# A change to a kernel

A Trainium2 kernel in raw Bass. Each change is traced through the code before it is run; then its result is given, and at the end why.

## The inputs

From the reference program:

~~~python
kernel_name = 'mk_cond_seq_d4_seqx_r8_cfd7d5'
~~~

The reference program's inputs, by name, type and shape:

~~~text
x: float32 [16, 128, 128]
condB_dt: float32 [16]
itok_B_34_63: int32 [16]
fside_Bx16xSxS_0: float32 [16, 16, 128, 128]
condB_gatescore: float32 [16]
condB_safetyscore: float32 [16]
mask_Bx1xSxS_bk0: bool [16, 1, 128, 128]
L0_cond_A_grid: float32 [2, 128, 128]
L0_cond_B_grid: float32 [3, 128, 128]
L1_cond_W_ada: float32 [128, 256]
L1_cond_b_ada: float32 [256]
L1_cond_Wq: float32 [128, 128]
L1_cond_bq: float32 [128]
L1_cond_Wk: float32 [128, 128]
L1_cond_bk: float32 [128]
L1_cond_Wv: float32 [128, 128]
L1_cond_bv: float32 [128]
L1_cond_Wo: float32 [128, 128]
L1_cond_bo: float32 [128]
L1_cond_W1: float32 [128, 512]
L1_cond_b1: float32 [512]
L1_cond_W2: float32 [512, 128]
L1_cond_b2: float32 [128]
L1_cond_g2: float32 [128]
L1_cond_beta2: float32 [128]
L2_cond_Wq: float32 [128, 128]
L2_cond_bq: float32 [128]
L2_cond_Wk: float32 [128, 128]
L2_cond_bk: float32 [128]
L2_cond_Wv: float32 [128, 128]
L2_cond_bv: float32 [128]
L2_cond_Wo: float32 [128, 128]
L2_cond_bo: float32 [128]
L2_cond_W1: float32 [128, 512]
L2_cond_b1: float32 [512]
L2_cond_W2: float32 [512, 128]
L2_cond_b2: float32 [128]
L2_cond_gamma1: float32 [128]
L2_cond_beta1: float32 [128]
L2_cond_gamma2: float32 [128]
L2_cond_beta2: float32 [128]
L3_cond_U: float32 [128, 32]
L3_cond_V: float32 [128, 32]
L3_cond_safety_bias: float32 [128]
L3_cond_gate_w1: float32 [32, 128]
L3_cond_gate_b1: float32 [32]
L3_cond_gate_w2: float32 [1, 32]
L3_cond_gate_b2: float32 [1]
L3_cond_resp_w: float32 [128, 32]
L3_cond_resp_b: float32 [128]
~~~

## The kernel

This version passes the check below. Parts that the changes do not touch are left out, as marked.

~~~python
from contextlib import ExitStack
import numpy as np
import concourse.bass as bass
from concourse import mybir
F32 = mybir.dt.float32
BF16 = mybir.dt.bfloat16
I32 = mybir.dt.int32
U32 = mybir.dt.uint32
U8 = mybir.dt.uint8
ALU = mybir.AluOpType
ACT = mybir.ActivationFunctionType
AX = mybir.AxisListType
ds = bass.ds
B, S, D, H, DH, FF = 16, 128, 128, 16, 8, 512
GB = 4
NG = B // GB
GW = GB * D
PR = H // 2
HU = H // 2
UW = HU * S
# ... lines 21 to 24 left out
HROWS = SLOTS * DH
TOK = B * S
LN_EPS = 1e-5
GS_EPS = 1e-8
NEG = -1e30
ISQ = float(DH) ** -0.5
MAGIC = 0x5F3759DF
C_ID, C_PD1, C_ND1, C_HD2, C_CAUS, C_FREQ, C_PHASE, C_QUART, C_GSM = 0, 128, 256, 384, 512, 640, 641, 642, 643
C_ALL = C_GSM + 2 * R
V_BADA, V_G2, V_BETA2, V_B1, V_GA1, V_BE1, V_GA2, V_BE2, V_B1B = 0, 2, 3, 4, 8, 9, 10, 11, 12
V_ALL = 16
def constants():
    c = np.zeros((128, C_ALL), np.float32)
    n = S
# ... lines 39 to 51 left out
    c[:, C_CAUS:C_CAUS + 128] = np.where(np.tril(np.ones((n, n), bool)), 0.0, NEG)
# ... lines 53 to 59 left out
def build(nc, a, out):
    ctx = ExitStack()
    with ctx:
# ... lines 63 to 66 left out
        X = sb("X", [128, B, D])
# ... lines 68 to 70 left out
        KS = sb("KS", [128, PR, 2, TOK], BF16)
        FS = sb("FS", [128, 4, HU, S])
        VP = sb("VP", [128, 2, H, 32])
        MSK = sb("MSK", [128, B, S], BF16)
        CST = sb("CST", [128, C_ALL])
        IDB = sb("IDB", [128, 128], BF16)
        CAUS = sb("CAUS", [128, 128], BF16)
# ... lines 78 to 102 left out
        NI = sb("NI", [128, B], I32)
        NY = sb("NY", [128, B])
        MX = sb("MX", [128, 4, HU])
        RSUM = sb("RSUM", [128, H])
# ... lines 107 to 113 left out
        P = ctx.enter_context(nc.psum_tensor("P", [128, 8, 512], F32))
        QKD = nc.dram_tensor("qk_parts", (2, 2, 3, 128, TOK), BF16, kind="Internal").ap()
        ident = CST[:, C_ID:C_ID + 128]
        pD1T = CST[:, C_PD1:C_PD1 + 128]
        nD1T = CST[:, C_ND1:C_ND1 + 128]
        hD2T = CST[:, C_HD2:C_HD2 + 128]
# ... lines 120 to 137 left out
        TI = early(128, B).bitcast(I32)
# ... lines 139 to 141 left out
        MU8 = early(1040, B * S // 4).bitcast(U8).rearrange("q (b k) -> q b k", b=B)
# ... lines 143 to 146 left out
        gws = sb("gws", [128, 16])
# ... lines 148 to 160 left out
        xn = work(0, 2, GB, D)
# ... lines 162 to 165 left out
        SE = work(0, 4, HU, S)
        pT = work(4096, 2, HU, S)
        cs = work(6144, 2, 2 * S)
# ... lines 169 to 174 left out
        ld_const, ld_vec, ld_w, ld_gs, ld_mask, ld_row = (sem(f"ld_{n}") for n in ("const", "vec", "w", "gs", "mask", "row"))
        f_landed = [sem(f"f_landed{g}") for g in range(NG)]
        fs_landed = [sem(f"fs_landed{k}") for k in range(5)]
        gs_dot, gs_norm, gs_step, gs_chain = sem("gs_dot"), sem("gs_norm"), sem("gs_step"), sem("gs_chain")
        su_pe, su_dve, su_act = sem("setup_pe"), sem("setup_dve"), sem("setup_act")
        zeros_set, mask_set, vrp_turned = sem("zeros_set"), sem("mask_set"), sem("biases_turned")
        s_prod, s_fT, s_fTp, s_H, s_U, s_df, s_stage, s_x0 = (sem(n) for n in (
            "stencil_products", "f_transposed", "fT_products", "H_ready", "U_ready", "df_ready", "stage_ready", "x_ready"))
        stats_st, stats_done, newton = sem("stats_st"), sem("stats_done"), sem("newton")
        p_norm, p_T, p_xT, p_back, p_nat, p_q, p_qf, p_r, p_q2, p_q3, p_v = (sem(n) for n in (
            "normed", "transposed", "xT_ready", "x_back", "x_natural", "qkv_ready", "qk_evacuated", "qk_rest", "qk_second",
# ... lines 186 to 188 left out
        rm_pe, rm_dve, su_chain, gs_mask, gs_inv, gs_pool = sem("resp_matrix_pe"), sem("resp_matrix_dve"), sem("setup_chain"), sem("gs_masked"), sem("gs_inverse"), sem("gs_pool")
        gs_log, ada_in, grt_ready = sem("gs_log"), sem("ada_weights_used"), sem("grt_ready")
        a_qk, a_add, a_max, a_sub, a_exp, a_T, a_pT, a_pv, a_cs, a_ct, a_rs, a_ctx, a_vp = (sem(n) for n in (
            "scores_ready", "biased", "max_ready", "shifted", "exp_done", "probs_transposed", "probsT_ready", "pv_done",
            "ctxT_copied", "ctx_back", "rowsum_inv", "ctx_ready", "v_padded"))
        o_cp, o_T, o_cT, o_wo, o_res, o_bo = (sem(n) for n in (
            "ctx_staged", "ctx_T", "ctxT_ready", "wo_done", "x1_ready", "x1_bias"))
        m_n, m_T, m_hT, m_f, m_g, m_y, m_t, m_u, m_d, m_x = (sem(n) for n in (
            "ff_normed", "ff_T", "ff_hT", "ff_up", "ff_gelu", "ff_down", "ff_biased", "ff_sum", "ff_diff", "ff_x"))
        r_cp, r_T, r_hT, r_pl, r_m, r_g1, r_h1, r_g2, r_ba, r_st, r_t, r_o, r_out = (sem(n) for n in (
            "l3_staged", "l3_T", "l3_hT", "l3_pooled", "l3_resp", "l3_gate1", "l3_h1", "l3_gate2", "l3_base", "l3_strength",
            "l3_biased", "l3_out", "out_written"))
        GS = R // 2
        N_CONST = 5 * 16
        N_VEC = 16 * 16
        N_STACK = 12 * 16
        N_GS = 3 * 16
        N_W = 14 * 16
        N_ROW = 11 * 16
        block = ctx.enter_context(nc.Block())
        @block.sync
        def _(sp):
            sp.dma_start(CST[:, :], a["consts"]).then_inc(ld_const, 16)
            sp.dma_start(GRID[:, 0:2, :], a["L0_cond_A_grid"].rearrange("c x y -> x c y")).then_inc(ld_const, 16)
            sp.dma_start(GRID[:, 2:5, :], a["L0_cond_B_grid"].rearrange("c x y -> x c y")).then_inc(ld_const, 16)
            sp.dma_start(DTB[:, :], a["condB_dt"][None, :].to_broadcast([128, B])).then_inc(ld_const, 16)
            sp.dma_start(TI, a["itok_B_34_63"][None, :].to_broadcast([128, B])).then_inc(ld_const, 16)
            for g in range(NG):
                sp.dma_start(fS[:, g, :].rearrange("p (b y) -> p b y", b=GB),
                             a["x"][GB * g:GB * g + GB].rearrange("b x y -> x b y")).then_inc(f_landed[g], 16)
            vecs = [("L1_cond_b_ada", V_BADA, 2), ("L1_cond_g2", V_G2, 1), ("L1_cond_beta2", V_BETA2, 1), ("L1_cond_b1", V_B1, 4),
                    ("L2_cond_gamma1", V_GA1, 1), ("L2_cond_beta1", V_BE1, 1), ("L2_cond_gamma2", V_GA2, 1),
                    ("L2_cond_beta2", V_BE2, 1), ("L2_cond_b1", V_B1B, 4)]
            for name, at, n in vecs:
                sp.dma_start(VR[at:at + n, :], a[name].rearrange("(n d) -> n d", n=n)).then_inc(ld_vec, 16)
            sp.dma_start(GB1[:, :], a["L3_cond_gate_b1"][:, None], allow_slow_non_contiguous=True).then_inc(ld_vec, 16)
            for i, name in enumerate(("L1_cond_bq", "L1_cond_bk", "L2_cond_bq", "L2_cond_bk")):
                sp.dma_start(VRP[i:i + 1, :], a[name][None, :]).then_inc(ld_vec, 16)
            sp.dma_start(WADA, a["L1_cond_W_ada"]).then_inc(ld_vec, 16)
            sp.dma_start(LW[0:R, :], a["L3_cond_gate_w1"]).then_inc(ld_vec, 16)
            for l in range(2):
                n = f"L{l + 1}_cond_"
                sp.dma_start(WQ0[:, l, 0, :], a[n + "Wq"]).then_inc(ld_w, 16)
# ... lines 232 to 234 left out
                sp.dma_start(W1[:, l, :], a[n + "W1"]).then_inc(ld_w, 16)
                sp.dma_start(W2[:, l, :, :], a[n + "W2"].rearrange("(c f) d -> f c d", c=NF)).then_inc(ld_w, 16)
            sp.dma_start(W2G[:, :], a["L3_cond_gate_w2"].rearrange("a b -> b a"), allow_slow_non_contiguous=True).then_inc(ld_w, 16)
            sp.dma_start(GB2[:, :], a["L3_cond_gate_b2"][None, :].to_broadcast([128, 1])).then_inc(ld_w, 16)
            for l in range(2):
                n = f"L{l + 1}_cond_"
                sp.dma_start(BVB[:, l, :], a[n + "bv"][None, :].to_broadcast([128, D])).then_inc(ld_row, 16)
                sp.dma_start(BOB[:, l, :], a[n + "bo"][None, :].to_broadcast([128, D])).then_inc(ld_row, 16)
                sp.dma_start(B2B[:, l, :], a[n + "b2"][None, :].to_broadcast([128, D])).then_inc(ld_row, 16)
            sp.dma_start(CB[:, 0, :], a["L3_cond_resp_b"][None, :].to_broadcast([128, D])).then_inc(ld_row, 16)
            sp.dma_start(CB[:, 1, :], a["L3_cond_safety_bias"][None, :].to_broadcast([128, D])).then_inc(ld_row, 16)
            sp.dma_start(GATE[:, :], a["condB_gatescore"][None, :].to_broadcast([128, B])).then_inc(ld_row, 16)
            sp.dma_start(SAFE[:, :], a["condB_safetyscore"][None, :].to_broadcast([128, B])).then_inc(ld_row, 16)
            sp.dma_start(MU8.bitcast(I32), a["mask_Bx1xSxS_bk0"].rearrange("b o q k -> q b (o k)")).then_inc(ld_row, 16)
            for u in range(6):
                for rows in (slice(0, 64), slice(64, 128)):
                    dst = FS[rows, u, :, :] if u < 4 else FS2[rows, u - 4, :, :]
                    sp.dma_start(dst, a["fside_Bx16xSxS_0"][u // 2, HU * (u % 2):HU * (u % 2) + HU, rows, :].rearrange("h q k -> q h k"))\
                      .then_inc(fs_landed[min(u, 4)], 16)
            sp.dma_start(gsb[:, 0, 0, :], a["L3_cond_U"]).then_inc(ld_gs, 16)
            sp.dma_start(gsb[:, 0, 1, :], a["L3_cond_V"]).then_inc(ld_gs, 16)
            sp.dma_start(LR[:, :], a["L3_cond_resp_w"]).then_inc(ld_gs, 16)
            def stacks(l):
                def parts(g):
                    sp.wait_ge(p_q3, 2 * (NG * l + g + 1))
                    for m in range(2):
                        sp.dma_start(QKD[l, m, :, :, g * GW:(g + 1) * GW].rearrange("s r t -> r s t"), qp[:, g % 2, m, :, :])\
                          .then_inc(parts_out[g % 2], 16)
                def gather(g, some=range(6)):
# ... lines 264 to 270 stand in the diff
                    if (l or g) and 0 in some:
                        sp.wait_ge(stacks_in, N_STACK * (NG * l + g))
                    for k in some:
                        h2, part = k // 3, k % 3
                        s0, n = ((0, 3), (3, 3), (6, 2))[part]
                        rows = slice(64 * h2 + DH * s0, 64 * h2 + DH * (s0 + n))
                        sp.dma_start(QS[rows, :, cols],
                                     QKD[l, 0, part:part + 1, 64 * h2:64 * h2 + 64, cols].rearrange("s (d r) t -> s d r t", r=PR)
                                     .to_broadcast([n, DH, PR, GW])).then_inc(stacks_in, 16)
                        sp.dma_start(KS[rows, :, h2, cols],
                                     QKD[l, 1, 0:n, 64 * h2:64 * h2 + 64, cols].rearrange("s (d r) t -> s d r t", r=PR)).then_inc(stacks_in, 16)
# ... lines 282 to 309 left out
            sp.wait_ge(r_out, 16 * NG)
        @block.gpsimd
        def _(pool):
            def products():
                for g in range(NG):
                    par = g % 2
                    f4 = fS[:, g, :].rearrange("p (b y) -> p b y", b=GB)
                    pool.wait_ge(f_landed[g], 16)
                    if g >= 2:
                        pool.wait_ge(s_df, g - 1)
# ... lines 320 to 325 stand in the diff
                src = V[:, ds(b, 1), :].rearrange("k o (r e) -> k (o r) e", r=PR)
                for h2 in range(2):
                    pool.tensor_copy(vp5[:, PR * par:PR * par + PR, h2, h2, 0:DH], src[:, :, DH * h2:DH * h2 + DH]).then_inc(a_vp, 1)
            def pad_first(l, b):
                src = V[:, b, :].rearrange("k (r e) -> k r e", r=PR)
                for h2 in range(2):
                    pool.tensor_copy(vp5[:, PR * b:PR * b + PR, h2, h2, 0:DH], src[:, :, DH * h2:DH * h2 + DH]).then_inc(a_vp, 1)
            def shift(u, c):
# ... lines 334 to 356 stand in the diff
            def gs_turn(k, par):
                s, d = gsb[:, par, :, :], gsb[:, 1 - par, :, :]
                pool.wait_ge(gs_mask, k + 1)
                pool.tensor_tensor(gpr[:, :, :], gcm[:, :, 1:R], s[:, :, 0:1].to_broadcast([128, 2, R - 1]), ALU.mult).then_inc(gs_pool, 1)
                pool.wait_ge(gs_inv, 2 * k + 1)
                pool.tensor_tensor(d[:, :, R - 1], s[:, :, 0], gws[:, 6:8], ALU.mult).then_inc(gs_pool, 1)
                pool.wait_ge(gs_inv, 2 * k + 2)
                pool.wait_ge(gs_pool, 3 * k + 1)
                pool.tensor_tensor(gpr[:, :, :], gpr[:, :, :], gws[:, 8:10, None].to_broadcast([128, 2, R - 1]), ALU.mult).then_inc(gs_pool, 1)
                pool.wait_ge(gs_pool, 3 * k + 3)
# ... lines 367 to 397 left out
        def _(pe):
            mm, tr = nc.tensor.matmul, nc.tensor.transpose
            pe.wait_ge(ld_const, N_CONST)
# ... lines 401 to 443 left out
            def project(l):
                pe.wait_ge(ld_w, N_W)
                def turn(g):
                    n, par = NG * l + g + 1, g % 2
                    pe.wait_ge(p_norm, n)
                    if g >= 2:
                        pe.wait_ge(p_xT, n - 2)
                        if l == 0:
                            pe.wait_ge(p_nat, g - 1)
                    for j in range(GB):
                        ins = tr(P[:, par, D * j:D * j + D], xn[:, par, j, :], ident)
                    ins.then_inc(p_T, 1)
                if l == 0:
                    pe.wait_ge(s_fTp, 3 * NG)
                    pe.wait_ge(s_U, NG)
                else:
                    pe.wait_ge(m_g, NF * NG)
# ... lines 461 to 467 stand in the diff
                    elif g == 0 and l:
                        pe.wait_ge(m_t, NG - 1)
                    elif g == 0:
                        pe.wait_ge(su_act, 8)
                    pe.wait_ge(p_xT, n)
                    if l == 0:
                        for j in range(GB):
                            ins = tr(P[:, par, D * j:D * j + D], xT[:, par, D * j:D * j + D], ident)
                        ins.then_inc(p_back, 1)
                    if g >= 2:
                        pe.wait_ge(p_qf, 4 * (n - 2))
                        pe.wait_ge(p_v, n - 2)
                    for m in range(2):
                        mm(P[:, 2 + 2 * par + m, :], WQK[:, l, m, :], xT[:, par, :], start=True, stop=True).then_inc(p_q, 1)
# ... lines 482 to 487 stand in the diff
                    if l or not isinstance(u, int) or u >= 2:
                        pe.wait_ge(a_add, u - 1)
                    b = 2 * i + c // 2
                    if c == 0:
                        pe.wait_ge(stacks_in, N_STACK * (NG * l + 1 + i // 2))
                    for k in range(2):
                        bank = P[:, 2 * (c % 2) + k, :]
                        mask = CAUS[:, None, :] if l else MSK[:, ds(b, 1), :]
                        mm(bank, IDB[:, :], mask.to_broadcast([128, 4, S]), start=True, stop=False, skip_group_check=True)
                        for r in range(2):
                            pr = 4 * (c % 2) + 2 * k + r
                            ins = mm(bank[:, 256 * r:256 * r + 256], QS[:, pr, ds(b * S, S)], KS[:, pr, :, ds(b * S, S)],
# ... lines 500 to 513 left out
                def transposes(u, c):
# ... lines 515 to 517 left out
                    for hh in range(HU):
                        ins = tr(P[:, 4 + hh // 4, S * (hh % 4):S * (hh % 4) + S], SE[:, c, hh, :], ident)
                    ins.then_inc(a_T, 1)
                def back(b, par):
# ... lines 522 to 526 left out
                    for m in range(2):
                        ins = tr(P[:, 7, S * m:S * m + S], cs[:, par, S * m:S * m + S], ident)
                    ins.then_inc(a_ct, 1)
                def pv(u, c, b):
# ... lines 531 to 535 left out
                    for h2 in range(2):
                        for r in range(4):
                            hh = 2 * r + h2
                            ins = mm(P[32 * r:32 * r + 32, 6, S * (c % 2):S * (c % 2) + S],
                                     VP[:, (c // 2) % 2, HU * (c % 2) + hh, :], pT[:, c % 2, hh, :],
                                     start=(h2 == 0), stop=(h2 == 1), skip_group_check=True)
                    ins.then_inc(a_pv, 1)
                def slot(i, c):
                    def live(lag):
                        return not isinstance(i, int) or 0 <= 4 * i + c - lag < NU
                    u = base + 4 * i + c
                    if live(0):
                        scores(u, i, c)
                    if live(3):
                        transposes(u - 3, (c + 1) % 4)
                    if c % 2 == 0 and live(6):
                        back(2 * i + c // 2 - 3, (c // 2 + 1) % 2)
                    if c % 2 and live(0):
                        gs_dots(GS * l + 2 * i + c // 2, i, c)
                    if live(4):
# ... lines 556 to 590 left out
            def feed_forward(l):
                def turn(g):
                    n = NG * l + g + 1
                    pe.wait_ge(m_n, n)
                    if g >= 2:
                        pe.wait_ge(m_hT, n - 2)
                    for j in range(GB):
                        ins = tr(P[:, g % 2, D * j:D * j + D], cS[:, g % 2, j, :], ident)
                    ins.then_inc(m_T, 1)
                def up(g):
                    n = NG * l + g + 1
                    pe.wait_ge(m_hT, n)
                    for f in range(NF):
                        if g:
                            pe.wait_ge(m_g, NF * (n - 2) + f + 1)
                        elif f < 2:
# ... lines 607 to 618 left out
                turn(0)
                turn(1)
                up(0)
                for g in range(1, NG):
                    if g + 1 < NG:
                        turn(g + 1)
# ... lines 625 to 638 left out
            def response_matrix(k):
# ... lines 640 to 645 left out
                else:
# ... lines 647 to 649 left out
                    elif k == 2:
                        ins = mm(P[:, 1, 128:128 + R], BST, BST[:, 0:R], start=True, stop=True)
                    elif k == 3:
# ... lines 653 to 656 left out
            for l in range(2):
                project(l)
                if l == 0:
                    pe.wait_ge(mask_set, 3)
                    pe.wait_ge(zeros_set, 4)
# ... lines 662 to 665 left out
            def turn(g):
                pe.wait_ge(m_x, NG + g + 1)
                if g == 1:
                    pe.wait_ge(rm_dve, 5)
                if g >= 2:
                    pe.wait_ge(r_hT, g - 1)
                for j in range(GB):
                    ins = tr(P[:, g % 2, D * j:D * j + D], X[:, GB * g + j, :], ident)
                ins.then_inc(r_T, 1)
# ... lines 675 to 677 left out
            turn(0)
            for g in range(NG):
                par = g % 2
                if g + 1 < NG:
                    turn(g + 1)
# ... lines 683 to 696 left out
        def _(act):
            af = nc.scalar.activation
            act.wait_ge(ld_const, N_CONST)
# ... lines 700 to 705 left out
            af(VRT[:, :].rearrange("n (h d r) -> n h d r", h=2, d=DH),
               VRP[:, :].rearrange("n (r h d) -> n h d r", h=2, d=DH), ACT.Copy).then_inc(vrp_turned, 1)
            act.wait_ge(ld_w, N_W)
            for l in range(2):
                for m in range(2):
                    af(WQK[:, l, m, :].rearrange("k (h d r) -> k h d r", h=2, d=DH),
                       WQ0[:, l, m, :].rearrange("k (r h d) -> k h d r", h=2, d=DH), ACT.Copy).then_inc(su_act, 1)
# ... lines 713 to 717 left out
            def project(l):
                def evac(g):
                    n, par = NG * l + g + 1, g % 2
                    act.wait_ge(p_T, n)
                    if g >= 2:
                        act.wait_ge(p_q, 3 * (n - 2))
                    if l == 0:
                        for j in range(GB):
                            b = GB * g + j
                            ins = af(xT[:, par, D * j:D * j + D], P[:, par, D * j:D * j + D], ACT.Identity,
                                     bias=ADA[:, 1, b:b + 1], scale=ADA[:, 0, b:b + 1])
                    else:
                        ins = af(xT[:, par, :], P[:, par, :], ACT.Identity, bias=COL[:, V_BE1:V_BE1 + 1],
                                 scale=COL[:, V_GA1:V_GA1 + 1])
                    ins.then_inc(p_xT, 1)
# ... lines 733 to 739 stand in the diff
                    for m in range(2):
                        act.wait_ge(p_q, 3 * (n - 1) + m + 1)
                        if m == 0 and g >= 2:
                            act.wait_ge(p_q3, 2 * (n - 2))
                            act.wait_ge(parts_out[par], 32 * (2 * l + g // 2))
                        for dst in (qf[:, par, m, :], qp[:, par, m, 0, :]):
                            af(dst, P[:, 2 + 2 * par + m, :], ACT.Identity, bias=BQK[:, 2 * l + m:2 * l + m + 1],
                               scale=ISQ if m == 0 else 1.0).then_inc(p_qf, 1)
# ... lines 748 to 753 stand in the diff
                    act.wait_ge(gs_mask, u + 1)
                    af(gws[:, 2:4], gcm[:, :, 0], ACT.Ln).then_inc(gs_log, 1)
                    act.wait_ge(gs_log, u + 1)
                    af(gws[:, 0:2], gws[:, 2:4], ACT.Exp, scale=0.5).then_inc(gs_norm, 1)
                def exps(u, c):
                    act.wait_ge(a_add if l else a_sub, u + 1)
                    af(SE[:, c, :, :], SE[:, c, :, :], ACT.Exp).then_inc(a_exp, 1)
                def evac(u, c):
                    act.wait_ge(a_T, u + 1)
                    if isinstance(u, int) and u == base:
                        act.wait_ge(parts_out[0], 32 * (NG // 2) * (l + 1))
                    if l or not isinstance(u, int) or u >= 2:
                        act.wait_ge(a_pv, u - 1)
                    af(pT[:, c % 2, :, :].rearrange("p h k -> p (h k)"), P[:, 4:6, :].rearrange("p a k -> p (a k)"), ACT.Copy).then_inc(a_pT, 1)
                def context(b, par):
                    act.wait_ge(a_pv, base + 2 * b + 2)
                    af(cs[:, par, :], P[:, 6, 0:2 * S], ACT.Copy).then_inc(a_cs, 1)
                def slot(i, c):
                    def live(lag):
                        return not isinstance(i, int) or 0 <= 4 * i + c - lag < NU
                    u = base + 4 * i + c
                    if c % 2 == 0 and live(1):
                        gs_norm_of(GS * l + 2 * i + c // 2 - 1)
                    if live(3):
                        evac(u - 3, (c - 3) % 4)
                    if live(1):
                        exps(u - 1, (c - 1) % 4)
                    if c % 2 and live(5):
# ... lines 782 to 798 left out
            def feed_forward(l):
                sc, bi, b1 = ((V_G2, V_BETA2, V_B1), (V_GA2, V_BE2, V_B1B))[l]
                def evac(g):
                    n = NG * l + g + 1
                    act.wait_ge(m_T, n)
                    if g >= 2:
                        act.wait_ge(m_f, NF * (n - 2))
                    af(cT[:, g % 2, :], P[:, g % 2, :], ACT.Identity, bias=COL[:, bi:bi + 1], scale=COL[:, sc:sc + 1]).then_inc(m_hT, 1)
                evac(0)
                evac(1)
                for g in range(NG):
                    n = NG * l + g + 1
                    if 0 < g < NG - 1:
                        evac(g + 1)
# ... lines 813 to 823 left out
            def evac(g):
                act.wait_ge(r_T, g + 1)
                if g >= 2:
                    act.wait_ge(r_m, g - 1)
                    act.wait_ge(r_pl, g - 1)
                af(cT[:, g % 2, :], P[:, g % 2, :], ACT.Copy).then_inc(r_hT, 1)
            evac(0)
            for g in range(NG):
                par, n = g % 2, g + 1
                if g + 1 < NG:
                    evac(g + 1)
# ... lines 835 to 837 left out
                af(pl[0:R, par, 4:4 + GB], P[0:R, 4 + par, 0:GB], ACT.Relu, bias=GB1[:, 0:1], scale=1.0 / S).then_inc(r_h1, 1)
# ... lines 839 to 843 left out
        def _(dve):
# ... lines 845 to 850 left out
            dve.wait_ge(ld_const, N_CONST)
            link(v.tensor_copy(EMB[:, 0, :], TI))
            link(v.tensor_scalar(EMB[:, 1, :], EMB[:, 0, :], 40.0, None, ALU.mult))
            link(v.tensor_scalar(EMB[:, 2, :], EMB[:, 1, :], CST[:, C_FREQ:C_FREQ + 1], None, ALU.mult))
            link(v.tensor_scalar(EMB[:, 3, :], EMB[:, 2, :], float(1 / (2 * np.pi)), CST[:, C_QUART:C_QUART + 1], ALU.mult, ALU.add))
            link(v.tensor_scalar(EMB[:, 3, :], EMB[:, 3, :], 12582912.0, None, ALU.add))
            link(v.tensor_scalar(EMB[:, 3, :], EMB[:, 3, :], -12582912.0, None, ALU.add))
# ... lines 858 to 860 left out
            link(v.scalar_tensor_tensor(EMB[:, 4, :], EMB[:, 3, :], -c1, EMB[:, 2, :], ALU.mult, ALU.add))
            link(v.scalar_tensor_tensor(EMB[:, 4, :], EMB[:, 3, :], -c2, EMB[:, 4, :], ALU.mult, ALU.add))
            link(v.scalar_tensor_tensor(EMB[:, 4, :], EMB[:, 3, :], -c3, EMB[:, 4, :], ALU.mult, ALU.add))
            link(v.tensor_scalar(EMB[:, 4, :], EMB[:, 4, :], CST[:, C_PHASE:C_PHASE + 1], None, ALU.add))
# ... lines 865 to 872 left out
            def rstd(k, half):
                def nl(ins):
                    newton_at[0] += 1
                    ins.then_inc(newton, 1)
                    dve.wait_ge(newton, newton_at[0])
                h = slice(half * B // 2, (half + 1) * B // 2)
                dve.wait_ge(stats_done, B * (k - 1) + (half + 1) * B // 2)
                me, mo, se, so = ST6[:, h, 1], ST6[:, h, 4], ST6[:, h, 2], ST6[:, h, 5]
                mean2, dev, r, x, g0, y = MV[:, h, 0], MV[:, h, 1], RS[:, h], NT[:, h], NI[:, h], NY[:, h]
                nl(v.tensor_tensor(dev, me, mo, ALU.subtract))
                nl(v.tensor_tensor(r, se, so, ALU.add))
                nl(v.scalar_tensor_tensor(dev, dev, 0.25, dev, ALU.mult, ALU.mult))
                nl(v.tensor_scalar(r, r, 1.0 / D, LN_EPS, ALU.mult, ALU.add))
                nl(v.tensor_tensor(x, r, dev, ALU.add))
                nl(v.tensor_scalar(g0, x.bitcast(I32), 1, None, ALU.arith_shift_right))
                nl(v.tensor_scalar(y.bitcast(I32), g0, -1.0, float(MAGIC), ALU.mult, ALU.add))
                nl(v.tensor_tensor(mean2, me, mo, ALU.add))
                for _ in range(3):
                    nl(v.tensor_tensor(r, y, y, ALU.mult))
                    nl(v.scalar_tensor_tensor(r, r, -0.5, x, ALU.mult, ALU.mult))
                    nl(v.scalar_tensor_tensor(y, r, 1.5, y, ALU.add, ALU.mult))
                nl(v.scalar_tensor_tensor(NMR[:, h], mean2, -0.5, y, ALU.mult, ALU.mult))
            def normed(dst, src, g, done):
                for j in range(GB):
                    b = GB * g + j
                    ins = v.tensor_scalar(dst[:, g % 2, j, :], src[:, b, :], NY[:, b:b + 1], NMR[:, b:b + 1], ALU.mult, ALU.add)
                ins.then_inc(done, 1)
            def vectors():
                dve.wait_ge(su_pe, 2)
                v.tensor_copy(W1T[:, :], P[:, 7, 0:R])
                v.tensor_copy(COL[:, :], P[:, 7, 64:64 + V_ALL]).then_inc(su_chain, 1)
                chain[0] += 1
                for m in range(2):
                    v.tensor_scalar(BQK[:, m:4:2], P[:, 7, 128 + m:132:2], 1.0 if m else ISQ, None, ALU.mult)
                dve.wait_ge(su_chain, chain[0])
                v.tensor_scalar(COL[:, V_BADA:V_BADA + 1], COL[:, V_BADA:V_BADA + 1], 1.0, None, ALU.add).then_inc(su_dve, 1)
            def stencil_products(g):
                par = g % 2
                dve.wait_ge(s_fT, g + 1)
                if g >= 2:
# ... lines 913 to 926 stand in the diff
                    dve.wait_ge(s_df, NG - 1)
                    normed(xn, X, 0, p_norm)
                dve.wait_ge(s_df, g + 1)
                for j in range(GB):
                    b = GB * g + j
# ... lines 932 to 948 stand in the diff
                    dve.wait_ge(su_act, 8)
                for g in range(NG):
                    par, n = g % 2, NG * l + g + 1
                    grp = slice(GB * g, GB * g + GB)
                    if l == 0:
                        dve.wait_ge(p_back, n)
                        v.tensor_tensor(X[:, grp, :], four(P[:, par, :]), BOB[:, 0:1, :].to_broadcast([128, GB, D]), ALU.add).then_inc(p_nat, 1)
                    for m in range(2):
                        dve.wait_ge(p_qf, 4 * (n - 1) + 2 * m + 2)
                        if n > 1:
                            dve.wait_ge(p_q3, 2 * (n - 2) + m + 1)
                        v.tensor_tensor(qr[:, m, :], qf[:, par, m, :], qp[:, par, m, 0, :], ALU.subtract).then_inc(p_r, 1)
                    dve.wait_ge(p_q, 3 * n)
                    v.tensor_tensor(V[:, grp, :], four(P[:, 6 + par, :]), BVB[:, l:l + 1, :].to_broadcast([128, GB, D]), ALU.add).then_inc(p_v, 1)
# ... lines 963 to 981 stand in the diff
                    u = base + 4 * i + c
                    k = GS * l + 2 * i + c // 2
                    ps = P[:, 2 * (c % 2):2 * (c % 2) + 2, :].rearrange("p a (h k) -> p (a h) k", k=S)
                    if live(0):
                        dve.wait_ge(a_qk, u + 1)
                        if l or not isinstance(u, int) or u >= 4:
                            dve.wait_ge(a_T, u - 3)
                        if l == 0:
                            if isinstance(i, int) and 4 * i + c in (4, 5):
                                dve.wait_ge(fs_landed[4], 64)
                                bias = FS2[:, c, :, :]
                            else:
                                dve.wait_ge(fs_landed[c], 32 * (i + 1 if c >= 2 or isinstance(i, int) and i == 0 else i))
                                bias = FS[:, c, :, :]
                            v.tensor_tensor(SE[:, c, :, :], ps, bias, ALU.add).then_inc(a_add, 1)
# ... lines 997 to 1003 stand in the diff
                            v.tensor_reduce(MX[:, c, :], SE[:, c, :, :], AX.X, ALU.max).then_inc(a_max, 1)
# ... lines 1005 to 1020 stand in the diff
                for k in range(8):
                    slot(k // 4, k % 4)
                with dve.Fori(2, B // 2) as i:
                    for c in range(4):
                        slot(i, c)
                x1 = V if l else X
                slot(NU // 4, 0)
                if l:
                    dve.wait_ge(a_vp, 2 * B * 2)
# ... lines 1030 to 1035 left out
                dve.wait_ge(p_norm, NG * (l + 1))
                rstd(2 * l + 2, 0)
                normed(cS, x1, 0, m_n)
                normed(cS, x1, 1, m_n)
                out_projection(l, 2)
                out_projection(l, 3)
            def out_projection(l, g):
# ... lines 1043 to 1046 left out
                if l == 0:
                    v.tensor_tensor(X[:, grp, :], ps, X[:, grp, :], ALU.add).then_inc(o_res, 1)
                else:
                    v.tensor_tensor(V[:, grp, :], ps, BOB[:, 1:2, :].to_broadcast([128, GB, D]), ALU.add).then_inc(o_bo, 1)
                    dve.wait_ge(o_bo, g + 1)
                    v.tensor_tensor(V[:, grp, :], V[:, grp, :], X[:, grp, :], ALU.add).then_inc(o_res, 1)
                dve.wait_ge(o_res, n)
                for j in range(GB):
                    stats(V if l else X, GB * g + j)
            def feed_forward(l):
                x1 = V if l else X
                rstd(2 * l + 2, 1)
                for g in range(2, NG):
                    dve.wait_ge(m_T, NG * l + g - 1)
                    normed(cS, x1, g, m_n)
                for g in range(NG):
                    par, n = g % 2, NG * l + g + 1
                    grp = slice(GB * g, GB * g + GB)
                    dve.wait_ge(m_y, n)
                    v.tensor_tensor(yS[:, par, :, :], four(P[:, 6 + par, :]), B2B[:, l:l + 1, :].to_broadcast([128, GB, D]), ALU.add).then_inc(m_t, 1)
                    dve.wait_ge(m_t, n)
                    if l == 0:
                        v.tensor_tensor(X[:, grp, :], yS[:, par, :, :], X[:, grp, :], ALU.add).then_inc(m_x, 1)
                        dve.wait_ge(m_x, n)
                        for j in range(GB):
                            stats(X, GB * g + j)
                        if g == 1:
                            dve.wait_ge(m_n, NG)
# ... lines 1075 to 1080 stand in the diff
                        v.tensor_tensor(yS[:, par, :, :], zS[:, par, :, :], X[:, grp, :], ALU.subtract).then_inc(m_d, 1)
                        dve.wait_ge(m_d, g + 1)
                        for j in range(GB):
                            b = GB * g + j
                            ins = v.scalar_tensor_tensor(X[:, b, :], yS[:, par, j, :], GATE[:, b:b + 1], X[:, b, :], ALU.mult, ALU.add)
                        ins.then_inc(m_x, 1)
                        for k in ((0,), (1, 2), (3,), (4,))[g]:
                            response_matrix(k)
            def response_matrix(k):
                dve.wait_ge(rm_pe, k + 1)
# ... lines 1091 to 1100 left out
            link(v.tensor_tensor(CB[:, 0, :], CB[:, 0, :], CB[:, 1, :], ALU.add))
            dve.wait_ge(su_act, 9)
            for g in range(NG):
# ... lines 1104 to 1107 left out
                v.tensor_reduce(pl[:, par, 0:GB], four(cT[:, par, :]), AX.X, ALU.add).then_inc(r_pl, 1)
                dve.wait_ge(r_m, n)
                v.tensor_tensor(yS[:, par, :, :], four(P[:, 2 + par, :]), CB[:, 0:1, :].to_broadcast([128, GB, D]), ALU.add).then_inc(r_t, 1)
                dve.wait_ge(r_ba, n)
                v.tensor_tensor(pl[:, par, 12:12 + GB], pl[:, par, 8:8 + GB], MOD[:, GB * g:GB * g + GB], ALU.mult).then_inc(r_st, 1)
# ... lines 1113 to 1116 left out
                for j in range(GB):
                    ins = v.scalar_tensor_tensor(zS[:, par, j, :], yS[:, par, j, :], pl[:, par, 12 + j:13 + j], X[:, GB * g + j, :], ALU.mult, ALU.add)
                ins.then_inc(r_o, 1)
_INS = ['x', 'condB_dt', 'itok_B_34_63', 'fside_Bx16xSxS_0', 'condB_gatescore', 'condB_safetyscore', 'mask_Bx1xSxS_bk0',
# ... lines 1121 to 1124 left out
def kernel(**inputs):
# ... lines 1126 to 1132 left out
    host["mask_Bx1xSxS_bk0"] = host["mask_Bx1xSxS_bk0"].view(_np.int32)
# ... lines 1134 to 1137 left out
    out = nc.dram_tensor("out_0", (B, S, D), F32, kind="ExternalOutput").ap()
# ... lines 1139 to 1141 left out
~~~

## The check

Each version is built for the chip and then run in the instruction-level simulator with its race detector on. The run must end, and the outputs must be finite and agree with the reference within bounds. A version can fail by a data race, a semaphore race, a deadlock, NaN or inf, wrong values, a read of memory that it has not written, or a refusal by the build. The simulator fills memory that was never written with NaN and refuses most reads of bytes that still belong to an earlier tile. The race detector takes semaphore waits and drains, with what follows from them, as order. Queue order serves between TensorE's matmuls and transposes, except in the row-tile case below; on another engine it does not order a compute instruction's write after an earlier compute instruction's read, whatever the distance. It also counts as data races, when nothing orders them, two engines on one PSUM bank and 32-partition quadrant, reads included; two matmuls from different row tiles of one tiling mode into one bank and quadrant; and two Pool instructions in which different Q7 cores both read or both write the same 16 partitions, the cores being counted from each operand's start partition. A wait on an engine's compute instruction covers its earlier compute instructions. Most reads of SBUF or PSUM bytes last written under another tensor's name are refused, padding included.

## Change 1, to the kernel above

~~~diff
--- before.py
+++ after.py
@@ -264,7 +264,7 @@
                     cols = slice(g * GW, (g + 1) * GW)
                     if g == 0:
                         if l == 0:
-                            sp.wait_ge(zeros_set, 3)
+                            sp.wait_ge(zeros_set, 4)
                         else:
                             sp.wait_ge(a_qk, NU)
                     sp.wait_ge(parts_out[g % 2], 32 * ((NG // 2) * l + g // 2 + 1))
@@ -320,6 +320,18 @@
                     for dst, m in ((AF, 0), (BFv, 2)):
                         pool.tensor_tensor(dst[:, par, :].rearrange("p (b y) -> p b y", b=GB), f4,
                                            GRID[:, m:m + 1, :].to_broadcast([128, GB, D]), ALU.mult).then_inc(s_prod, 1)
+            pool.wait_ge(ld_const, N_CONST)
+            products()
+            vp5 = VP[:, :, :, :].rearrange("k p (r h2) (w e) -> k (p r) h2 w e", h2=2, w=2)
+            pool.memset(VP[:, :, :, :], 0.0).then_inc(zeros_set, 1)
+            pool.wait_ge(zeros_set, 1)
+            for h2 in range(2):
+                pool.memset(vp5[:, :, h2, h2, DH:DH + 1], 1.0).then_inc(mask_set, 1)
+            pool.tensor_scalar(CAUS[:, :], CST[:, C_CAUS:C_CAUS + 128], 1.0, 0.0, ALU.mult, ALU.add).then_inc(zeros_set, 1)
+            pool.wait_ge(ld_row, N_ROW)
+            pool.tensor_scalar(MSK[:, :, :], MU8, NEG, 0.0, ALU.mult, ALU.add).then_inc(mask_set, 1)
+            pool.memset(KS[0:64, :, 1, :].bitcast(U32), 0).then_inc(zeros_set, 1)
+            pool.memset(KS[64:128, :, 0, :].bitcast(U32), 0).then_inc(zeros_set, 1)
             def pad_v(l, b, par):
                 u = NU * l
                 pool.wait_ge(a_pv, u + 2 * b - 2)
@@ -334,23 +346,6 @@
                 pool.wait_ge(a_max, u + 1)
                 pool.tensor_tensor(SE[:, c, :, :], SE[:, c, :, :],
                                    MX[:, c, :, None].to_broadcast([128, HU, S]), ALU.subtract).then_inc(a_sub, 1)
-            pool.wait_ge(ld_const, N_CONST)
-            products()
-            pool.memset(VP[:, :, :, :], 0.0).then_inc(zeros_set, 1)
-            pool.wait_ge(zeros_set, 1)
-            pool.memset(KS[0:64, :, 1, :].bitcast(U32), 0).then_inc(zeros_set, 1)
-            pool.wait_ge(zeros_set, 2)
-            pool.memset(KS[64:128, :, 0, :].bitcast(U32), 0).then_inc(zeros_set, 1)
-            pool.wait_ge(zeros_set, 3)
-            vp5 = VP[:, :, :, :].rearrange("k p (r h2) (w e) -> k (p r) h2 w e", h2=2, w=2)
-            for h2 in range(2):
-                pool.memset(vp5[:, :, h2, h2, DH:DH + 1], 1.0).then_inc(mask_set, 1)
-                pool.wait_ge(mask_set, h2 + 1)
-            pool.tensor_scalar(CAUS[:, :], CST[:, C_CAUS:C_CAUS + 128], 1.0, 0.0, ALU.mult, ALU.add).then_inc(zeros_set, 1)
-            pool.wait_ge(zeros_set, 4)
-            pool.wait_ge(ld_row, N_ROW)
-            pool.tensor_scalar(MSK[:, :, :], MU8,
-                               NEG, 0.0, ALU.mult, ALU.add).then_inc(mask_set, 1)
             pool.wait_ge(p_v, NG)
             pad_first(0, 0)
             pad_first(0, 1)
@@ -461,7 +456,7 @@
                 turn(0)
                 for g in range(NG):
                     n, par = NG * l + g + 1, g % 2
-                    if g + 1 < NG:
+                    if g + 1 < NG and g != 1:
                         turn(g + 1)
                     if g == 1:
                         pe.wait_ge(*((m_t, NG) if l else (s_stage, NG)))
@@ -482,6 +477,8 @@
                     for j in range(GB):
                         ins = mm(P[:, 6 + par, D * j:D * j + D], xT[:, par, D * j:D * j + D], WV[:, l, :], start=True, stop=True)
                     ins.then_inc(p_q, 1)
+                    if g == 1:
+                        turn(2)
             def attention(l):
                 base = NU * l
                 def scores(u, i, c):
@@ -733,7 +730,7 @@
                 evac(0)
                 for g in range(NG):
                     n, par = NG * l + g + 1, g % 2
-                    if g + 1 < NG:
+                    if g + 1 < NG and g != 1:
                         evac(g + 1)
                     if n == 1:
                         act.wait_ge(s_stage, NG)
@@ -748,6 +745,8 @@
                     for m in range(2):
                         act.wait_ge(p_r, 2 * (n - 1) + m + 1)
                         af(qp[:, par, m, 1, :], qr[:, m, :], ACT.Copy).then_inc(p_q2, 1)
+                    if g == 1:
+                        evac(2)
             def attention(l):
                 base = NU * l
                 def gs_norm_of(u):
@@ -913,14 +912,16 @@
                     dve.wait_ge(s_df, g - 1)
                 for m in (2, 0, 1):
                     v.tensor_tensor(four(fT[:, par, m, :]), four(P[:, par, :]), GRT[:, m:m + 1, :].to_broadcast([128, GB, D]), ALU.mult).then_inc(s_fTp, 1)
-            stencil_products(0)
-            for g in range(NG):
+            def subtract_flux(g):
                 par = g % 2
-                if g + 1 < NG:
-                    stencil_products(g + 1)
                 dve.wait_ge(s_H, g + 1)
                 dve.wait_ge(s_prod, 2 * g + 2)
                 v.tensor_tensor(AF[:, par, :], AF[:, par, :], P[:, 2 + par, :], ALU.subtract).then_inc(s_U, 1)
+            stencil_products(0)
+            stencil_products(1)
+            subtract_flux(0)
+            for g in range(NG):
+                par = g % 2
                 if g == NG - 1:
                     vectors()
                     rstd(1, 0)
@@ -932,17 +933,18 @@
                     ins = v.scalar_tensor_tensor(X[:, b, :], P[:, 4 + par, D * j:D * j + D],
                                                  DTB[:, b:b + 1], fS[:, g, D * j:D * j + D], ALU.mult, ALU.add)
                 ins.then_inc(s_stage, 1)
+                if g + 1 < NG:
+                    subtract_flux(g + 1)
                 dve.wait_ge(s_stage, g + 1)
                 v.tensor_scalar(X[:, GB * g:GB * g + GB, :], X[:, GB * g:GB * g + GB, :], 0.0, None, ALU.max).then_inc(s_x0, 1)
                 dve.wait_ge(s_x0, g + 1)
+                if g + 2 < NG:
+                    stencil_products(g + 2)
                 for j in range(GB):
                     stats(X, GB * g + j)
             def project(l):
-                normed(xn, X, 1, p_norm)
-                rstd(2 * l + 1, 1)
-                for g in range(2, NG):
-                    dve.wait_ge(p_T, NG * l + g - 1)
-                    normed(xn, X, g, p_norm)
+                if l == 0:
+                    normed(xn, X, 1, p_norm)
                 if l == 0:
                     dve.wait_ge(ld_row, N_ROW)
                     dve.wait_ge(mask_set, 3)
@@ -963,19 +965,27 @@
                     for m in range(2):
                         dve.wait_ge(p_q2, 2 * (n - 1) + m + 1)
                         v.tensor_tensor(qp[:, par, m, 2, :], qr[:, m, :], qp[:, par, m, 1, :], ALU.subtract).then_inc(p_q3, 1)
+                    if g == 0:
+                        rstd(2 * l + 1, 1)
+                        for later in range(2, NG):
+                            dve.wait_ge(p_T, NG * l + later - 1)
+                            normed(xn, X, later, p_norm)
             def attention(l):
                 base = NU * l
                 def gs_copy(k, i, c):
                     dve.wait_ge(gs_dot, k + 1)
                     v.tensor_tensor(gcm[:, :, :], P[:, 7, 256:256 + 2 * R].rearrange("p (m c) -> p m c", m=2),
                                     CST[:, None, ds(C_GSM + k, R)].to_broadcast([128, 2, R]), ALU.mult).then_inc(gs_mask, 1)
-                def gs_scale(k):
-                    dve.wait_ge(gs_norm, k + 1)
-                    v.tensor_scalar(gws[:, 4:6], gws[:, 0:2], GS_EPS, None, ALU.add).then_inc(gs_chain, 1)
-                    dve.wait_ge(gs_chain, k + 1)
-                    v.reciprocal(gws[:, 6:8], gws[:, 4:6]).then_inc(gs_inv, 1)
-                    dve.wait_ge(gs_inv, 2 * k + 1)
-                    v.tensor_tensor(gws[:, 8:10], gws[:, 6:8], gws[:, 6:8], ALU.mult).then_inc(gs_inv, 1)
+                def gs_scale(k, step):
+                    if step == 0:
+                        dve.wait_ge(gs_norm, k + 1)
+                        v.tensor_scalar(gws[:, 4:6], gws[:, 0:2], GS_EPS, None, ALU.add).then_inc(gs_chain, 1)
+                    elif step == 1:
+                        dve.wait_ge(gs_chain, k + 1)
+                        v.reciprocal(gws[:, 6:8], gws[:, 4:6]).then_inc(gs_inv, 1)
+                    else:
+                        dve.wait_ge(gs_inv, 2 * k + 1)
+                        v.tensor_tensor(gws[:, 8:10], gws[:, 6:8], gws[:, 6:8], ALU.mult).then_inc(gs_inv, 1)
                 def slot(i, c):
                     def live(lag):
                         return not isinstance(i, int) or 0 <= 4 * i + c - lag < NU
@@ -997,7 +1007,7 @@
                         else:
                             v.tensor_reduce(MX[:, c, :], ps, AX.X, ALU.max).then_inc(a_max, 1)
                     if c % 2 == 0 and live(1):
-                        gs_scale(k - 1)
+                        gs_scale(k - 1, 0)
                     if live(0):
                         if l == 0:
                             dve.wait_ge(a_add, u + 1)
@@ -1005,16 +1015,22 @@
                         else:
                             dve.wait_ge(a_max, u + 1)
                             v.tensor_tensor(SE[:, c, :, :], ps, MX[:, c, :, None].to_broadcast([128, HU, S]), ALU.subtract).then_inc(a_add, 1)
+                    if c % 2 == 0 and live(1):
+                        gs_scale(k - 1, 1)
+                    if c % 2 == 0 and live(6):
+                        row_sums(2 * i + c // 2 - 3)
+                    if c % 2 == 0 and live(1):
+                        gs_scale(k - 1, 2)
                     if c % 2 == 0 and live(6):
                         context(2 * i + c // 2 - 3)
                     if c % 2 and live(0):
                         gs_copy(k, i, c)
+                ct = P[:, 7, 0:2 * S].rearrange("p (h e) -> p h e", h=H)
+                def row_sums(b):
+                    dve.wait_ge(a_ct, B * l + b + 1)
+                    v.reciprocal(RSUM[:, :], ct[:, :, DH]).then_inc(a_rs, 1)
                 def context(b):
-                    n = B * l + b
-                    ct = P[:, 7, 0:2 * S].rearrange("p (h e) -> p h e", h=H)
-                    dve.wait_ge(a_ct, n + 1)
-                    v.reciprocal(RSUM[:, :], ct[:, :, DH]).then_inc(a_rs, 1)
-                    dve.wait_ge(a_rs, n + 1)
+                    dve.wait_ge(a_rs, B * l + b + 1)
                     dst = CTX[:, b, :] if isinstance(b, int) else CTX[:, ds(b, 1), :].rearrange("p o d -> p (o d)")
                     v.tensor_tensor(dst.rearrange("p (h d) -> p h d", h=H), ct[:, :, 0:DH],
                                     RSUM[:, :, None].to_broadcast([128, H, DH]), ALU.mult).then_inc(a_ctx, 1)
@@ -1075,6 +1091,7 @@
                             rstd(3, 0)
                             dve.wait_ge(m_T, NG)
                             normed(xn, X, 0, p_norm)
+                            normed(xn, X, 1, p_norm)
                     else:
                         v.tensor_tensor(zS[:, par, :, :], yS[:, par, :, :], V[:, grp, :], ALU.add).then_inc(m_u, 1)
                         dve.wait_ge(m_u, g + 1)
~~~

### Trace

1. Hunks in order.
- SP gather: `zeros_set` wait 3 becomes 4.
- Pool setup moves up and is reordered: VP memset, ones memsets, CAUS, MSK, then the two KS memsets. The waits on `zeros_set` 2, 3, 4 and `mask_set` 1, 2 are removed.
- PE `project`: `turn(2)` moves to the end of trip g=1 (banks 0/1, `p_T`).
- ACT `project`: `evac(2)` moves likewise (xT, `p_xT`).
- DVE stencil: `subtract_flux` is split out; `stencil_products` runs two ahead (AF, fT, banks 0 to 3, `s_U`, `s_fTp`).
- DVE `project`: `rstd(2l+1, 1)` and normed 2, 3 move to the end of trip g=0; normed 1 of layer 1 moves into `feed_forward` (xn, NY, NMR, `p_norm`).
- DVE attention: `gs_scale` is cut into three steps; `row_sums` is cut from `context` (gws, RSUM, bank 7).

2. `zeros_set` counts. New increments: VP 1, CAUS 2, KS low 3, KS high 4. SP's 4 covers both KS memsets before the gather DMAs write KS. PE's `zeros_set, 4` and `mask_set, 3` (ones, ones, MSK) are still full totals. `pool.wait_ge(zeros_set, 1)` stands before any later increment is issued. No count is ambiguous.

3. Pool neighbours once the waits are gone. New queue after `pool.wait_ge(zeros_set, 1)`:
- a: memset vp5 h2=0, start partition 0
- b: memset vp5 h2=1, start 0
- c: CAUS, start 0
- `pool.wait_ge(ld_row, N_ROW)`, a DMA semaphore, which orders no Pool instruction
- d: MSK, partitions 0 to 127, start 0
- e: `KS[0:64, :, 1, :]`, start 0
- f: `KS[64:128, :, 0, :]`, start 64

The check counts cores from each operand's start partition. In a to e core k writes partitions 16k to 16k+15. In f, partitions 64 to 79 belong to core 0, 80 to 95 to core 1, 96 to 111 to core 2, 112 to 127 to core 3.

4. Do e and f conflict? e writes partitions 0 to 63, f 64 to 127; no 16-partition group is shared. Closed.

5. Do d and f conflict? d writes partitions 64 to 79 of MSK with core 4; f writes partitions 64 to 79 of KS with core 0. Different Q7 cores both write the same 16 partitions, which is the rule the check states, and it names partitions, not bytes. Between d and f stand only e and no wait. The Trainium skill, "GPSIMD Engine Reference", states that consecutive Pool instructions are no barrier between cores: a core starts the next instruction as soon as its own share is done. The same holds for a, b and c against f. In the old order f had `zeros_set, 2` in front, covering the VP memset and `products`, and `zeros_set, 3` behind. Both are removed. The pair d/f is unordered on every schedule.

6. After f. The next printed Pool lines are `pool.wait_ge(p_v, NG)` and `pad_first(0, 0)`, which writes vp5 on 128 partitions from start 0. `p_v` comes from DVE; PE waits `zeros_set, 4` only after `project(l)`, so no printed chain puts f before `pad_first`. Partitions 64 to 127 again see cores 0 to 3 against 4 to 7: a second unordered pair. The ones memsets remain covered by DVE's `mask_set, 3` ahead of `p_v`.

7. PE/ACT/DVE `project`, l=0, for deadlock. PE g=0: turn(0), turn(1) need `p_norm` 1, 2; DVE gives normed 0 in the stencil loop and normed 1 at the start. PE issues `p_q` 1 to 3. DVE trip 0 ends, then `rstd(1, 1)`, `p_T` 1 for later=2, `p_T` 2 for later=3, both already given. PE g=1 issues `p_back` 2 and `p_q` 4 to 6, then turn(2) needs `p_norm` 3, `p_xT` 1, `p_nat` 1, all given. ACT g=1 needs `p_r` 3, 4 from DVE trip 1, which needs `p_back` 2, `p_qf` 6, 8; then `evac(2)` needs `p_T` 3, `p_q` 3. PE g=2: turn(3) needs `p_norm` 4, `p_xT` 2, `p_nat` 2; ACT `evac(3)` needs `p_T` 4, `p_q` 6. g=3 adds no turn. The chain completes.

8. Banks in that order. turn(2) writes bank 0 after `p_nat` 1 and `p_xT` 1, the last readers; turn(3) writes bank 1 after `p_nat` 2 and `p_xT` 2. normed 2 overwrites xn slot 0 after `p_T` 1, normed 3 slot 1 after `p_T` 2.

9. X and NY. normed 2, 3 read X batches 8 to 15 before trips 2, 3 write them; those writes wait `p_back` 3, 4, which follow `p_xT`, `p_T`, `p_norm` 3, 4. The moved `rstd` writes NY 8:16, unread by normed 0, 1; its earlier readers in `feed_forward` are covered through `m_T`. For l=1, normed 1 in `feed_forward` reads X 4 to 7 after `m_x` 2 and NY 4:8 after `rstd(3, 0)`. It writes xn slot 1 after `m_T, NG`. What else shares xn's bytes is in lines left out. `p_norm` values stay 5, 6, then 7, 8.

10. Stencil. DVE order: sp0, sp1, sf0, [stage0, sf1, sp2], [stage1, sf2, sp3], [stage2, sf3], [vectors, stage3]. sp2 waits `s_fT` 3 and `s_df` 1; sf2 waits `s_H` 3 and `s_prod` 6; Pool's g=2 needs `s_df` 1. `s_fTp` still reaches 12 and `s_U` 4, each in group order. PE's stencil lines are left out, so a cycle there cannot be traced.

11. Attention. Each `gs_scale` step keeps its wait: `gs_norm` k+1, `gs_chain` k+1, `gs_inv` 2k+1. `row_sums(b)` writes RSUM; while slots with `live(0)` still follow, the earlier read by `context(b-1)` is followed by DVE waits on its own `a_add`/`a_max` in later slots, and a wait on an instruction covers earlier ones, as before the split; in the tail slots `row_sums(b)` has its own wait on `a_ct` b+1, which PE's `back(b)` raises after `a_ctx` of `context(b-1)`. `context` waits `a_rs`, which follows `a_ct`. `ct` is defined before the slots run. No new bank 7 pairing appears.

12. Weighing. The reorderings in steps 7 to 11 close on the waits traced there, apart from PE's unprinted stencil code and what else shares xn's bytes. The Pool pair of step 5, the MSK write against `pool.memset(KS[64:128, :, 0, :]...)`, is unordered on every schedule and comes in setup, right after `products`, whose waits up to `s_df` 2 lie early in the stencil. Step 6 would follow it. The check is expected to stop on a data race between Q7 cores on partitions 64 to 127.

Verdict before the run: it fails with a data race (chance of passing: 10 in 100).

### Result

The version failed with a data race.

~~~text
RaceCondition: Serialization hazard (Pool instruction with Q7 core 4 writing SBUF partitions 64-79 then Pool instruction with Q7 core 0 writing SBUF partitions 64-79): the earlier instruction is Pool instruction #18 and engine Pool is only synchronized with Pool instructions through #14 when the current instruction issues; two Q7 cores both reading, or both writing, the same 16 SBUF partitions at the same time can corrupt data and hang the Pool engine (seen on trn2 hardware). Make the Pool engine wait for the earlier instruction's completion before it issues the current one.
Earlier instruction:
I-374 :  PL TensorScalarPtr wait:S[ld_row]>=176 out=[dt.bfloat16@MSK_set:[[2048, 128], [1, 2048]]] in=[dt.uint8@V_set+4160:[[8192, 128], [1, 2048]], -1000000000000000000000000000000, 0] op0=AluOpType.mult reverse0=False op1=AluOpType.add reverse1=False apply_transpose=False is_tensor_scalar_addr=False is_scalar_tensor_tensor=False is_tensor_tensor_scan=False negate_second_output=False  update:S[mask_set]++1
Current instruction:
I-376 :  PL Memset out=[dt.uint32@KS_set+1048576:[[16384, 64], [2048, 8], [1, 1024]]] mode=Const constant=0  update:S[zeros_set]++1
~~~

## Trying a fix

Steps 5 and 6 found it: #18 is the `MSK` write (core 4), the current one is the upper `KS` memset (core 0), and #14 is the `VP` memset counted by `zeros_set` 1. Both sides of that memset need a completion wait, `pad_first` included.

~~~diff
--- before.py
+++ after.py
@@ -332,5 +332,7 @@
             pool.tensor_scalar(MSK[:, :, :], MU8, NEG, 0.0, ALU.mult, ALU.add).then_inc(mask_set, 1)
             pool.memset(KS[0:64, :, 1, :].bitcast(U32), 0).then_inc(zeros_set, 1)
+            pool.wait_ge(mask_set, 3)
             pool.memset(KS[64:128, :, 0, :].bitcast(U32), 0).then_inc(zeros_set, 1)
+            pool.wait_ge(zeros_set, 4)
             def pad_v(l, b, par):
                 u = NU * l
~~~

`mask_set` 3 is that semaphore's full total and covers the ones memsets, `CAUS` and `MSK`; the lower `KS` memset shares no partition with the upper one. `zeros_set` 4, also a full total, keeps `pad_first` behind. Every counted increment is issued before its wait, so neither wait can deadlock. The remaining risk is a second fault in the moved stencil or in `xn` slot 1, whose neighbours are left out. Chance of passing: 86 in 100.

The patched version passed the check.

The run confirms that ordering the upper `KS` memset on both sides is enough for the check; the patched version was not run on a chip. The patch cures the fault. It gives up the overlap of that memset with the `MSK` write, while the two `KS` memsets may still overlap and the change's reorderings stay. No run left out the `zeros_set` 4 wait alone, so none shows that the `pad_first` pair fails without it.

## Why change 1 failed

The check decides: two Pool instructions in which different Q7 cores both read or both write the same 16 partitions need a completion wait or an explicit drain between them, the cores being counted from each operand's start partition. The kernel before the change had `pool.wait_ge(zeros_set, 2)` before the upper memset and `pool.wait_ge(zeros_set, 3)` after it. The `ld_row` wait that remained orders DMAs alone. The message adds that such an overlap can corrupt data and hang the Pool engine, as seen on trn2.

The trace in hindsight. Step 5 decided it. The CAUS write and the ones memsets, also listed there as unordered against the upper memset, fit the message but were not the pair reported. Step 6's pair was not reached, and the patched version orders it. Step 6's pair would be ordered already if SP called `gather(0)` before `parts(1)`, since SP waits `zeros_set` 4 in `gather(0)`, and `p_v` 4 follows ACT's `parts_out[1]` wait at g = 3. Those calls stand in left-out lines, so the statement in the fix that `pad_first` too needs a new wait is not settled by the printed code. Step 9 is too broad in putting what else shares xn's bytes in left-out lines: `SE = work(0, 4, HU, S)` is printed at the same offset as `xn = work(0, 2, GB, D)`. The text before the patched run repeats this in saying that the neighbours of `xn` slot 1 are left out. Step 10 left a possible cycle open because PE's stencil code is not printed; the patched version keeps that reordering, and the moved `turn(2)` and `evac(2)` of steps 7 and 8, and its run ended and passed.

To carry over. When waits between Pool instructions are removed or reordered, list the start partition of each operand and count the cores from it. Where two of the instructions both read or both write the same 16 partitions with different cores, a completion wait or an explicit drain has to order them, even if the tensors differ. An instruction that writes from start partition 64 is such a case against neighbours on either side that write those partitions from start 0.
